# A change to a kernel

A Trainium2 kernel in Tile for eight cores. Each change is traced through the code before it is run; then its result is given, and at the end why.

## The inputs

From the reference program:

~~~python
kernel_name = 'mk_macaron_d1_jaxref_r8_19b785'
_drawn_inputs = setup_float32
def setup_float32(seed: int=0):
    np.random.seed(seed)
    _w = jnp.asarray
    def _L0_attn_setup():
        import jax, jax.numpy as jnp
        from jax import lax
        import numpy as np
        D_MODEL, D_INNER, D_STATE, D_CONV, DT_RANK = (128, 256, 16, 4, 64)
        B, L = (2, 128)
        key = jax.random.key(0)
        ks = jax.random.split(key, 10)
        s = lambda *sh: 1.0 / np.sqrt(sh[0])
        return {'x': jax.random.normal(ks[0], (B, L, D_MODEL), jnp.float32), 'W_in': jax.random.normal(ks[1], (D_MODEL, 2 * D_INNER), jnp.float32) * s(D_MODEL), 'conv_w': jax.random.normal(ks[2], (D_INNER, D_CONV), jnp.float32) * s(D_CONV), 'conv_b': jax.random.normal(ks[3], (D_INNER,), jnp.float32) * 0.1, 'W_x': jax.random.normal(ks[4], (D_INNER, DT_RANK + 2 * D_STATE), jnp.float32) * s(D_INNER), 'W_dt': jax.random.normal(ks[5], (DT_RANK, D_INNER), jnp.float32) * s(DT_RANK), 'b_dt': jax.random.uniform(ks[6], (D_INNER,), jnp.float32, -4.0, -2.0), 'A_log': jnp.log(jnp.broadcast_to(jnp.arange(1, D_STATE + 1, dtype=jnp.float32), (D_INNER, D_STATE))), 'D_param': jnp.ones((D_INNER,), jnp.float32), 'W_out': jax.random.normal(ks[7], (D_INNER, D_MODEL), jnp.float32) * s(D_INNER)}
    _L0_attn_in = _L0_attn_setup()
    def _L0_ffn_setup():
        import jax, jax.numpy as jnp
        import numpy as np
        B, S, H = (2, 128, 128)
        E, F = (8, 512)
        GATE_TEMP = 0.1
        key = jax.random.key(0)
        ks = jax.random.split(key, 6)
        s_h = 1.0 / np.sqrt(H)
        s_f = 1.0 / np.sqrt(F)
        return {'hidden_states': jax.random.normal(ks[0], (B, S, H), dtype=jnp.float32), 'w_router': jax.random.normal(ks[1], (H, E), dtype=jnp.float32) * s_h, 'w_gating': jax.random.normal(ks[2], (H, E), dtype=jnp.float32) * s_h, 'w_gate': jax.random.normal(ks[3], (E, H, F), dtype=jnp.float32) * s_h, 'w_up': jax.random.normal(ks[4], (E, H, F), dtype=jnp.float32) * s_h, 'w_down': jax.random.normal(ks[5], (E, F, H), dtype=jnp.float32) * s_f}
    _L0_ffn_in = _L0_ffn_setup()
    _d = {'L0_attn_x': _L0_attn_in['x'], 'L0_attn_W_in': _L0_attn_in['W_in'], 'L0_attn_conv_w': _L0_attn_in['conv_w'], 'L0_attn_conv_b': _L0_attn_in['conv_b'], 'L0_attn_W_x': _L0_attn_in['W_x'], 'L0_attn_W_dt': _L0_attn_in['W_dt'], 'L0_attn_b_dt': _L0_attn_in['b_dt'], 'L0_attn_A_log': _L0_attn_in['A_log'], 'L0_attn_D_param': _L0_attn_in['D_param'], 'L0_attn_W_out': _L0_attn_in['W_out'], 'L0_ffn_w_router': _L0_ffn_in['w_router'], 'L0_ffn_w_gating': _L0_ffn_in['w_gating'], 'L0_ffn_w_gate': _L0_ffn_in['w_gate'], 'L0_ffn_w_up': _L0_ffn_in['w_up'], 'L0_ffn_w_down': _L0_ffn_in['w_down']}
    _x0 = _d['L0_attn_x']
    _d['L0_attn_x'] = jax.random.normal(jax.random.fold_in(jax.random.key(0), 1), (4, 1024, 128), dtype=_x0.dtype)
    del _x0
    return _d
def setup_float32(seed=0):
    import zlib
    import numpy as np
    out = dict(_drawn_inputs(seed))
    spreads = {'L0_attn_D_param': (1.0, 0.2)}
    factors = {}
    for name, (base, spread) in spreads.items():
        noise = np.random.default_rng([zlib.crc32(name.encode()), seed]).standard_normal(out[name].shape)
        drawn = base * np.exp(spread * noise) if base else spread * noise
        out[name] = jnp.asarray(drawn.astype(out[name].dtype))
    for name, factor in factors.items():
        out[name] = (out[name] * factor).astype(out[name].dtype)
    return out
def setup_inputs():
    return {k: jnp.asarray(v).astype(jnp.bfloat16) for k, v in setup_float32(0).items()}
~~~

## The kernel

This version passes the check below.

~~~python
import functools
import math
import concourse.bass as bass
import concourse.tile as tile
from concourse import mybir
from concourse.libnrt import (
    TRN2_NUM_CORES_PER_NODE,
    PhysicalAddress,
    get_dma_mask_from_physical,
    logical_to_physical_core_id,
)
BF = mybir.dt.bfloat16
F32 = mybir.dt.float32
AF = mybir.ActivationFunctionType
OP = mybir.AluOpType
AX = mybir.AxisListType
ET = mybir.EngineType
NODE = TRN2_NUM_CORES_PER_NODE
NE, H, F, DI, NS = 8, 128, 512, 256, 16
NCH = 2
TC = 512
TO = 256
BOTH = ("core_a", "core_b")
def input_shard_spec():
    return {
        "L0_attn_x": (BOTH, None, None),
        "L0_attn_W_dt": (None, "hbm"),
        "L0_attn_b_dt": ("hbm",),
        "L0_attn_A_log": ("hbm", None),
        "L0_attn_D_param": ("hbm",),
    }
@functools.cache
def _phys(base, r, node_id_4):
    return logical_to_physical_core_id(base + r, node_id_4, trn_type="TRN2")
def _route(arm, to_rank, skip=0, count=16):
    base = arm.logical - arm.logical % 8
    dst = _phys(base, to_rank, arm.node_id_4)
    full = get_dma_mask_from_physical(int(arm) % NODE, dst)
    eng = [e for e in range(16) if full >> e & 1 and not skip >> e & 1][:count]
    assert len(eng) == count, (eng, count)
    mask = sum(1 << e for e in eng)
    return PhysicalAddress.from_phys(dst), mask
def _transfer(arm, to_rank, src, dst, sem, skip=0, count=8):
    pa, mask = _route(arm, to_rank, skip, count)
    return bass.RemoteDMATransfer(
        dma_engine_mask=mask,
        srcs=[src],
        dsts=[bass.Dst(dst, rid=pa.rid, pnc=pa.pnc, write_sem=sem.sem)],
        alu_op=bass.HOSTGEN_ALU_COPY,
    ), mask
def kernel(tc: tile.TileContext, ins: dict, outs: list) -> None:
    nc = tc.nc
    out = outs[0]
    I = {k.replace("L0_attn_", "").replace("L0_ffn_", ""): v for k, v in ins.items()}
    from contextlib import ExitStack
    with ExitStack() as es:
        P1 = es.enter_context(tc.sbuf_pool(name="const", bufs=1))
        silu_load = P1.tile([128, 3], F32, name="silu_load")
        W2 = es.enter_context(tc.sbuf_pool(name="work", bufs=2))
        W3 = es.enter_context(tc.sbuf_pool(name="work3", bufs=3))
        WA = es.enter_context(tc.sbuf_pool(name="decay", bufs=6))
        W4 = es.enter_context(tc.sbuf_pool(name="work4", bufs=4))
        WD = es.enter_context(tc.sbuf_pool(name="diags", bufs=7))
        PS = es.enter_context(tc.psum_pool(name="ps", bufs=2))
        PS1 = es.enter_context(tc.psum_pool(name="ps1", bufs=1))
        XN = [P1.tile([128, 16 + TC], BF, name=f"XN{c}") for c in range(NCH)]
        Y = [P1.tile([128, 2, TO], BF, name=f"Y{c}") for c in range(NCH)]
        G = [P1.tile([128, 8, 2 * H], BF, name=f"G{c}") for c in range(NCH)]
        for c in range(NCH):
            nc.gpsimd.memset(XN[c][:, 0:16], 0.0)
            nc.vector.memset(G[c][:].rearrange("p r f -> p (r f)").bitcast(F32), 0.0)
        cc = es.enter_context(
            tc.collective(
                replica_groups=[list(range(8))],
                shared_outs=[*(t[:] for t in XN), *(t[:] for t in Y), *(t[:] for t in G)],
                sems=3 * NCH,
            )
        )
        sem_x, sem_y, sem_g = cc.sems[0:NCH], cc.sems[NCH:2 * NCH], cc.sems[2 * NCH:3 * NCH]
        es.enter_context(tc.manual_schedule(engines={ET.Activation, ET.Pool, ET.PE}))
        pid = nc.sync.partition_id()
        hb = nc.sync.snap(pid % 2)
        xin = P1.tile([128, NCH, 2 * H], BF, name="xin")
        xv = I["x"][:, :, :].rearrange("b (c h p j) d -> (b h) p c (j d)", c=NCH, h=2, p=128, j=2)
        nc.sync.dma_start(out=xin[:], in_=xv[bass.ds(hb, 1), :, :, :].rearrange("h p c f -> p (h c) f"))
        wr = P1.tile([128, 2, NE], BF, name="wr")
        nc.scalar.dma_start(out=wr[:, 0, :], in_=I["w_router"][:, :])
        nc.scalar.dma_start(out=wr[:, 1, :], in_=I["w_gating"][:, :])
        wg = P1.tile([128, NE, F], BF, name="wg")
        wu = P1.tile([128, NE, F], BF, name="wu")
        wd = P1.tile([128, NE, 4, H], BF, name="wd")
        for e0, e1 in ((0, 1), (1, 2), (2, 4), (4, 8)):
            nc.sync.dma_start(out=wg[:, e0:e1, :], in_=I["w_gate"][e0:e1, :, :].rearrange("e h f -> h e f"))
            nc.sync.dma_start(out=wu[:, e0:e1, :], in_=I["w_up"][e0:e1, :, :].rearrange("e h f -> h e f"))
            nc.scalar.dma_start(
                out=wd[:, e0:e1].rearrange("p e c h -> p e (c h)"),
                in_=I["w_down"][e0:e1, :, :].rearrange("e (p c) h -> p e (c h)", c=4),
            )
        ohb = nc.sync.snap(1 - hb)
        win = P1.tile([128, 3, 128], BF, name="win")
        wiv = I["W_in"][:, :].rearrange("h (q d) -> q h d", d=128)
        cwv = I["conv_w"][:, :].rearrange("(q d) k -> q (d k)", q=2)
        cwb = P1.tile([128, 2, 128, 4], BF, name="cwb")
        cb = P1.tile([1, 2, 128], BF, name="cb")
        cbc = P1.tile([128, 2], BF, name="cbc")
        cbv = I["conv_b"][:].rearrange("(q d) -> q d", q=2)
        wx = P1.tile([128, 2, 96], BF, name="wx")
        wxv = I["W_x"][:, :].rearrange("(q d) c -> q d c", q=2)
        for i, r in ((0, hb), (1, ohb)):
            nc.sync.dma_start(out=win[:, i, :], in_=wiv[bass.ds(r, 1), :, :].rearrange("q h d -> h (q d)"))
            nc.sync.dma_start(
                out=cwb[:, i].rearrange("p d k -> p (d k)"),
                in_=cwv[bass.ds(r, 1), :].rearrange("q f -> (q f)").partition_broadcast(128),
            )
            nc.sync.dma_start(out=cb[:, i, :], in_=cbv[bass.ds(r, 1), :])
            nc.sync.dma_start(out=cbc[:, i:i + 1], in_=cbv[bass.ds(r, 1), :].rearrange("q d -> d q"))
            nc.sync.dma_start(out=wx[:, i, :], in_=wxv[bass.ds(r, 1), :, :].rearrange("q d c -> d (q c)"))
        nc.sync.dma_start(
            out=win[:, 2, :], in_=wiv[bass.ds(nc.sync.snap(hb + 2), 1), :, :].rearrange("q h d -> h (q d)")
        )
        wdt = P1.tile([64, 128], BF, name="wdt")
        nc.sync.dma_start(out=wdt[:], in_=I["W_dt"][:, :])
        bdt = P1.tile([128, 1], BF, name="bdt")
        nc.sync.dma_start(out=bdt[:], in_=I["b_dt"][:].rearrange("(d o) -> d o", o=1))
        alog = P1.tile([128, NS], BF, name="alog")
        nc.sync.dma_start(out=alog[:], in_=I["A_log"][:, :])
        dpb = P1.tile([128, 1], BF, name="dpb")
        nc.sync.dma_start(out=dpb[:], in_=I["D_param"][:].rearrange("(d o) -> d o", o=1))
        wo = P1.tile([128, 2, H], BF, name="wo")
        nc.sync.dma_start(out=wo[:], in_=I["W_out"][:, :].rearrange("(s d) h -> d s h", s=2))
        mhalf = P1.tile([128, 4], F32, name="mhalf")
        nc.gpsimd.memset(mhalf[:], -0.5)
        ident = P1.tile([128, 128], BF, name="ident")
        nc.gpsimd.memset(ident[:], 1.0)
        nc.gpsimd.affine_select(
            out=ident[:], in_=ident[:], pattern=[[1, 128]], compare_op=OP.is_equal, fill=0.0,
            base=0, channel_multiplier=-1,
        )
        base = P1.tile([128, 2, 2, NE], F32, name="base")
        nc.gpsimd.memset(base[:, :, 0], math.e)
        nc.gpsimd.memset(base[:, :, 1], math.exp(10.0))
        ones = P1.tile([1, TC], BF, name="ones")
        nc.gpsimd.memset(ones[:], 1.0)
        def diag(out, in_, n):
            nc.gpsimd.affine_select(
                out=out, in_=in_.unsqueeze(2).to_broadcast([128, n, 128]),
                pattern=[[0, n], [1, 128]], compare_op=OP.is_equal, fill=0.0, base=0, channel_multiplier=-1,
            )
        nc.scalar.activation(silu_load[:, 0:1], mhalf[:, 0:1], AF.Exp)
        def busy(lhs, rhs, n, cols):
            for i in range(n):
                nc.tensor.matmul(warm[:, 0:cols], lhs, rhs, start=True, stop=True)
        warm = PS1.tile([128, TC], F32, name="warm", tag="py")
        busy(ident[:], ident[:].unsqueeze(1).to_broadcast([128, 2, 128]), 22, 256)
        K = {}
        def variance(X):
            st = W2.tile([128, 2, 6], F32, name="st")
            mv = W2.tile([128, 2, 2], F32, name="mv")
            for j in range(2):
                nc.vector.bn_stats(st[:, j], X[:, j])
                nc.vector.bn_aggr(mv[:, j], st[:, j])
            ve = W2.tile([128, 2], F32, name="ve")
            nc.vector.tensor_scalar(ve[:], mv[:, :, 1], 1e-5, None, op0=OP.add)
            return mv, ve
        def rstd(V):
            rs = W2.tile([128, 2], F32, name="rs")
            nc.gpsimd.tensor_tensor(rs[:], V[1][:], mhalf[:, 0:2], op=OP.pow)
            return V[0], rs
        def normalize(X, V):
            mv, rs = V
            xn = W3.tile([128, 2, H], BF, name="xn")
            for j in range(2):
                nc.vector.tensor_scalar(
                    xn[:, j], X[:, j], mv[:, j, 0:1], rs[:, j:j + 1], op0=OP.subtract, op1=OP.mult
                )
            return xn
        def chain(shape, dt, name):
            if K.get("free"):
                return PS1.tile(shape, dt, name=name, tag="py")
            return PS.tile(shape, dt, name=name, tag="m")
        def transposed(xn):
            pt = chain([128, 2, 128], BF, "pt")
            for j in range(2):
                nc.tensor.transpose(pt[:, j], xn[:, j], ident[:])
            return pt
        def flip(P):
            P["pt"] = transposed(P["xn"])
        def flipped(P):
            P["xT"] = W2.tile([128, 2, 128], BF, name="xT")
            nc.vector.tensor_copy(P["xT"][:], P["pt"][:])
        def logits(P):
            xT = P["xT"]
            pl = chain([128, 2, 2, NE], F32, "pl")
            for j in range(2):
                nc.tensor.matmul(pl[:, j], xT[:, j], wr[:], start=True, stop=True)
            P["pl"] = pl
        def exponents(P):
            pl = P["pl"]
            mx = W2.tile([128, 2, 2], F32, name="mx")
            nc.vector.tensor_reduce(mx[:], pl[:], axis=AX.X, op=OP.max)
            lg = W2.tile([128, 2, 2, NE], F32, name="lg")
            nc.vector.tensor_tensor(
                lg[:], pl[:], mx[:].unsqueeze(3).to_broadcast([128, 2, 2, NE]), op=OP.subtract
            )
            P["lg"] = lg
        def exps(P, on_pool=False):
            lg = P["lg"]
            P["ex"] = ex = W2.tile([128, 2, 2, NE], F32, name="ex")
            if on_pool:
                nc.gpsimd.tensor_tensor(ex[:], base[:], lg[:], op=OP.pow)
            else:
                nc.scalar.activation(ex[:, :, 0], lg[:, :, 0], AF.Exp)
                nc.scalar.activation(ex[:, :, 1], lg[:, :, 1], AF.Exp, scale=10.0)
        def weigh(P):
            ex = P["ex"]
            sm = W2.tile([128, 2, 2], F32, name="sm")
            nc.vector.tensor_reduce(sm[:], ex[:], axis=AX.X, op=OP.add)
            pp = W2.tile([128, 2, NE], F32, name="pp")
            nc.vector.tensor_tensor(pp[:], ex[:, :, 0], ex[:, :, 1], op=OP.mult)
            sp = W2.tile([128, 2], F32, name="sp")
            nc.vector.tensor_reduce(sp[:], pp[:], axis=AX.X, op=OP.add)
            ss = W2.tile([128, 2], F32, name="ss")
            nc.vector.tensor_tensor(ss[:], sm[:, :, 0], sm[:, :, 1], op=OP.mult)
            nc.vector.scalar_tensor_tensor(ss[:], ss[:], 1e-9, sp[:], op0=OP.mult, op1=OP.add)
            rc = W2.tile([128, 2], F32, name="rc")
            nc.vector.reciprocal(rc[:], ss[:])
            cw = W2.tile([128, NE, 2], F32, name="cw")
            nc.vector.scalar_tensor_tensor(
                cw[:].rearrange("p e j -> p j e"), pp[:], 0.5, rc[:].unsqueeze(2).to_broadcast([128, 2, NE]),
                op0=OP.mult, op1=OP.mult,
            )
            raw = P["R"]
            dc = W2.tile([128, NE - 2, 2, 128], BF, name="dc")
            for ep in range(raw // 2, NE // 2):
                diag(
                    dc[:, 2 * ep - raw:2 * ep + 2 - raw].rearrange("p e j t -> p (e j) t"),
                    cw[:, 2 * ep:2 * ep + 2].rearrange("p e j -> p (e j)"), 4,
                )
            P["xe"] = W2.tile([128, NE - 2, TO], BF, name="xe")
            P.update(dc=dc, cw=cw)
        def scale(P, ep):
            raw = P["R"]
            if raw > 2:
                pb = PS1.tile([128, 2, 2, 128], F32, name="pb", tag="py")
            else:
                pb = PS.tile([128, 2, 2, 128], F32, name="pb", tag="m")
            for k in range(2):
                for j in range(2):
                    nc.tensor.matmul(pb[:, k, j], P["xn"][:, j], P["dc"][:, 2 * ep + k - raw, j], start=True, stop=True)
            P["pb", ep] = pb
        def scaled(P, ep):
            raw = P["R"]
            nc.scalar.copy(
                P["xe"][:, 2 * ep - raw:2 * ep + 2 - raw, :], P["pb", ep][:].rearrange("p k j t -> p k (j t)")
            )
        def ffn(P, X, hooks):
            xf = P["xT"][:].rearrange("p j t -> p (j t)")
            P["X"] = X
            hidden = {}
            raw = P["R"]
            def down(i):
                e, cp = divmod(i, 2)
                if i == 0:
                    P["both"] = PS1.tile([128, 2, 2, H], F32, name="acc")
                    P["acc"] = P["both"][:, 0]
                    P["raw", 0] = P["both"][:, 1]
                if 1 <= e < min(raw, 3) and cp == 0:
                    P["raw", e] = PS.tile([128, 2, H], F32, name="raw", tag="m")[:]
                if e == 3:
                    P["raw", 3] = P["both"][:, 1]
                to, first, last = (P["raw", e], e, e) if e < raw else (P["acc"], raw, NE - 1)
                for k in range(2):
                    c = 2 * cp + k
                    for j in range(2):
                        nc.tensor.matmul(
                            to[:, j], hidden[i][:, k, j * 128:(j + 1) * 128], wd[:, e, c, :],
                            start=(e == first and c == 0 and j == 0), stop=(e == last and c == 3 and j == 1),
                        )
            for i in range(2 * NE):
                e, cp = divmod(i, 2)
                for f in hooks.get(i, ()):
                    f()
                g = PS.tile([128, 2, TO], F32, name="g")
                u = PS.tile([128, 2, TO], F32, name="u")
                for k in range(2):
                    wsl = slice(2 * cp + k, F, 4)
                    nc.tensor.matmul(g[:, k], wg[:, e, wsl], xf, start=True, stop=True)
                for k in range(2):
                    wsl = slice(2 * cp + k, F, 4)
                    nc.tensor.matmul(
                        u[:, k], wu[:, e, wsl], xf if e < raw else P["xe"][:, e - raw, :], start=True, stop=True
                    )
                sg = W4.tile([128, 2, TO], BF, name="sg")
                nc.scalar.activation(sg[:], g[:], AF.Silu)
                hh = W4.tile([128, 2, TO], BF, name="hh")
                nc.vector.tensor_tensor(hh[:], u[:], sg[:], op=OP.mult)
                hidden[i] = hh
                if i >= 2:
                    down(i - 2)
                yield
            for i in (2 * NE - 2, 2 * NE - 1):
                down(i)
                yield
        def fold(P, e):
            R = W2.tile([128, 2, H], F32, name="XR")
            for j in range(2):
                nc.vector.scalar_tensor_tensor(
                    R[:, j], P["raw", e][:, j], P["cw"][:, e, j:j + 1], P["X"][:, j], op0=OP.mult, op1=OP.add
                )
            P["X"] = R[:]
        def back(P, R):
            nc.vector.tensor_tensor(R[:], P["acc"], P["X"], op=OP.add)
        def send_x(c, xn2):
            pt = transposed(xn2)
            xs = W2.tile([128, TO], BF, name="xs")
            nc.vector.tensor_copy(xs[:].rearrange("h (p j) -> h j p", j=2), pt[:])
            for arm in tc.SwitchCoreId([ET.Pool]):
                r = arm.logical % 8
                at = 16 + (r % 2) * TO
                t1, m1 = _transfer(arm, r, xs[:], XN[c][:, at:at + TO], sem_x[c])
                t2, m2 = _transfer(arm, r ^ 1, xs[:], XN[c][:, at:at + TO], sem_x[c], skip=m1)
                cc.remote_dma_fused([t1, t2])
        def mamba_setup():
            Aneg = P1.tile([128, NS], F32, name="Aneg")
            af = P1.tile([128, NS], F32, name="af")
            nc.gpsimd.tensor_copy(af[:], alog[:])
            nc.gpsimd.tensor_tensor(Aneg[:], base[:, 0, 0, 0:1].to_broadcast([128, NS]), af[:], op=OP.pow)
            nc.gpsimd.tensor_scalar(Aneg[:], Aneg[:], -1.0, None, op0=OP.mult)
            cbf = P1.tile([128, 2], F32, name="cbf")
            nc.gpsimd.tensor_copy(cbf[:], cbc[:])
            bdtf = P1.tile([128, 1], F32, name="bdtf")
            nc.gpsimd.tensor_copy(bdtf[:], bdt[:])
            diagD = P1.tile([128, 128], BF, name="diagD")
            nc.gpsimd.tensor_tensor(diagD[:], ident[:], dpb[:, 0:1].to_broadcast([128, 128]), op=OP.mult)
            wh = P1.tile([128, 3, 128], BF, name="wh")
            nc.gpsimd.tensor_scalar(wh[:], win[:], 0.5, None, op0=OP.mult)
            cbh = P1.tile([1, 2, 128], BF, name="cbh")
            nc.gpsimd.tensor_scalar(cbh[:], cb[:], 0.5, None, op0=OP.mult)
            wk = P1.tile([128, 2, 4, 128], BF, name="wk")
            for i in range(2):
                for k in range(4):
                    nc.gpsimd.tensor_tensor(wk[:, i, k, :], wh[:, i, :], cwb[:, i, :, k], op=OP.mult)
            K.update(Aneg=Aneg, bdtf=bdtf, diagD=diagD, wh=wh, cbh=cbh, cbf=cbf, wk=wk)
        def dt_weights():
            pw = PS.tile([64, 2, 128], BF, name="pw", tag="m")
            for i in range(2):
                nc.tensor.transpose(pw[:, i], wx[:, i, 0:64], ident[:])
            K["wxT"] = P1.tile([64, 2, 128], BF, name="wxT")
            nc.vector.tensor_copy(K["wxT"][:], pw[:])
        def dt_weights2():
            wxT = K["wxT"]
            pv = PS.tile([128, 2, 128], F32, name="pv", tag="m")
            for i in range(2):
                nc.tensor.matmul(pv[:, i], wxT[:, i], wdt[:], start=True, stop=True)
            wc = P1.tile([128, 2, 128], BF, name="wc")
            nc.vector.tensor_copy(wc[:], pv[:])
            K.update(wc=wc)
        def silu2(out, p, by_tanh, bias=0.0):
            if by_tanh:
                th = W2.tile([128, TC], BF, name="th")
                nc.scalar.activation(th[:], p[:], AF.Tanh)
                nc.vector.scalar_tensor_tensor(out, th[:], 1.0, p[:], op0=OP.add, op1=OP.mult)
            else:
                nc.scalar.activation(out, p[:], AF.Silu, scale=2.0, bias=bias)
        def prefix(c, S):
            xc = P1.tile([128, 2, TC], BF, name=f"xc{c}")
            sz = P1.tile([128, TC], BF, name=f"sz{c}")
            bc = P1.tile([128, 32, 4], BF, name=f"bc{c}")
            S.update(xc=xc, sz=sz, bc=bc, dg={})
            T = {}
            def arrive():
                cc.wait_inc(sem_x[c], 16, acquire=[XN[c][:, 16:16 + TC]])
                if c + 1 < NCH:
                    nc.gpsimd.tensor_copy(XN[c + 1][:, 13:16], XN[c][:, 16 + TC - 3:16 + TC])
            def conv(i, k0, k1):
                if k0 == 0:
                    T[i] = PS.tile([128, TC], F32, name="pc", tag="m")
                    if c:
                        nc.tensor.matmul(T[i][:], K["cbh"][:, i], ones[:], start=True, stop=False)
                for k in range(k0, k1):
                    nc.tensor.matmul(
                        T[i][:], K["wk"][:, i, k, :], XN[c][:, 13 + k:13 + k + TC],
                        start=(c == 0 and k == 0), stop=(k == 3),
                    )
            def act(i):
                silu2(xc[:, i], T[i], c > 0, 0.0 if c else K["cbf"][:, i:i + 1])
            def z():
                T[2] = PS.tile([128, TC], F32, name="pz", tag="m")
                nc.tensor.matmul(T[2][:], K["wh"][:, 2], XN[c][:, 16:16 + TC], start=True, stop=True)
            def actz():
                silu2(sz[:], T[2], False)
            def project_bc():
                pbc = PS.tile([128, 4, 32], F32, name="pbc", tag="m")
                for j in range(4):
                    for i in range(2):
                        nc.tensor.matmul(
                            pbc[:, j], xc[:, i, j * 128:(j + 1) * 128], wx[:, i, 64:96], start=(i == 0), stop=(i == 1)
                        )
                nc.vector.tensor_copy(bc[:].rearrange("p n j -> p j n"), pbc[:])
            def project_dt():
                S["pdt"] = PS.tile([128, TC], F32, name="pdt", tag="m")
                for i in range(2):
                    nc.tensor.matmul(S["pdt"][:], K["wc"][:, i], xc[:, i], start=(i == 0), stop=(i == 1))
            return {
                "arrive": arrive, "a": lambda: conv(0, 0, 2), "b": lambda: conv(0, 2, 4), "z": z, "actz": actz,
                "c": lambda: conv(1, 0, 2), "d": lambda: conv(1, 2, 4), "act0": lambda: act(0), "act1": lambda: act(1),
                "bc": project_bc, "dt": project_dt,
            }
        def bcdiag(S, k):
            dg = WD.tile([128, 2, 2, 4, 128], BF, name="dg")
            for w in range(2):
                diag(
                    dg[:, w].rearrange("p n j t -> p (n j) t"),
                    S["bc"][:, 16 * w + 2 * k:16 * w + 2 * k + 2, :].rearrange("p n j -> p (n j)"), 8,
                )
            S["dg"][k] = dg
        def steps(c, S):
            dt = P1.tile([128, TC], F32, name=f"dt{c}")
            nc.scalar.activation(dt[:], S["pdt"][:], AF.Softplus, bias=K["bdtf"][:, 0:1])
            dtx = W2.tile([128, TC], BF, name="dtx")
            nc.vector.tensor_tensor(dtx[:], dt[:], S["xc"][:, 0], op=OP.mult)
            S.update(dt=dt, dtx=dtx, dA={})
        def flip_dtx(c, S):
            ptx = PS.tile([128, 4, 128], BF, name="ptx", tag="m")
            for j in range(4):
                nc.tensor.transpose(ptx[:, j], S["dtx"][:, j * 128:(j + 1) * 128], ident[:])
            dtxT = P1.tile([128, 4, 128], BF, name=f"dtxT{c}")
            nc.vector.tensor_copy(dtxT[:], ptx[:])
            S["dtxT"] = dtxT
        def decay(S, n):
            dA = WA.tile([128, TC], F32, name="dA")
            nc.scalar.activation(dA[:], S["dt"][:], AF.Exp, scale=K["Aneg"][:, n:n + 1])
            S["dA"][n] = dA
        LEAD = 4
        def inputs(S, n):
            pb = PS.tile([128, 4, 128], F32, name="pB", tag="g")
            for j in range(4):
                nc.tensor.matmul(pb[:, j], S["dtxT"][:, j], S["dg"][n // 2][:, 0, n % 2, j], start=True, stop=True)
            S["pB", n] = pb
        def outputs(S, n):
            for j in range(4):
                nc.tensor.matmul(
                    S["py"][:, j * 128:(j + 1) * 128], S["hT", n][:, j], S["dg"][n // 2][:, 1, n % 2, j], start=False,
                    stop=(n == NS - 1 and j == 3),
                )
        def skip(c, S):
            S["py"] = PS1.tile([128, TC], F32, name="py", tag="py" if c else "acc")
            nc.tensor.matmul(S["py"][:], K["diagD"][:], S["xc"][:, 0], start=True, stop=False)
        def scans(hooks):
            inputs(S[0], 0)
            skip(0, S[0])
            for m in range(NCH * NS):
                c, n = divmod(m, NS)
                if n == 0:
                    S[c]["h"] = {}
                for f in hooks.get(m, ()):
                    f()
                if m + 1 < NCH * NS:
                    inputs(S[(m + 1) // NS], (m + 1) % NS)
                if c + 1 < NCH:
                    hc = P1.tile([128, TC], BF, name=f"h{c}_{n}")
                else:
                    hc = W3.tile([128, TC], BF, name="hc")
                S[c]["h"][n] = hc
                nc.vector.tensor_tensor_scan(
                    out=hc[:], data0=S[c]["dA"].pop(n)[:],
                    data1=S[c].pop(("pB", n))[:].rearrange("p j t -> p (j t)"),
                    initial=S[c - 1]["h"][n][:, TC - 1:TC] if c else 0.0, op0=OP.mult, op1=OP.add,
                )
                ph = PS.tile([128, 4, 128], BF, name="ph", tag="u")
                for j in range(4):
                    nc.tensor.transpose(ph[:, j], hc[:, j * 128:(j + 1) * 128], ident[:])
                if n + LEAD < NS:
                    decay(S[c], n + LEAD)
                hT = W4.tile([128, 4, 128], BF, name="hT")
                nc.scalar.copy(hT[:], ph[:])
                S[c]["hT", n] = hT
                if m >= 2:
                    outputs(S[(m - 2) // NS], (m - 2) % NS)
        def gate_y(S):
            S["yg"] = W2.tile([128, TC], BF, name="yg")
            nc.vector.tensor_tensor(S["yg"][:], S["py"][:], S["sz"][:], op=OP.mult)
        def send_y(c, S):
            yg = S["yg"]
            for arm in tc.SwitchCoreId([ET.Pool]):
                r = arm.logical % 8
                hbs = r % 2
                t1, m1 = _transfer(arm, r, yg[:, hbs * TO:(hbs + 1) * TO], Y[c][:, hbs], sem_y[c])
                t2, m2 = _transfer(arm, r ^ 1, yg[:, (1 - hbs) * TO:(2 - hbs) * TO], Y[c][:, hbs], sem_y[c], skip=m1)
                cc.remote_dma_fused([t1, t2])
        X2 = [P1.tile([128, 2, H], F32, name=f"X2_{c}") for c in range(NCH)]
        def project(c, X1):
            cc.wait_inc(sem_y[c], 16, acquire=[Y[c][:]])
            po = chain([128, 2, H], F32, "po")
            for j in range(2):
                for s in range(2):
                    nc.tensor.matmul(po[:, j], Y[c][:, s, j:TO:2], wo[:, s], start=(s == 0), stop=(s == 1))
            nc.vector.tensor_tensor(X2[c][:], po[:], X1[:], op=OP.add)
        ov = out[:, :, :].rearrange("b (c h p j) d -> c h p b (j d)", c=NCH, h=2, p=128, j=2)
        def send_out(c, P):
            X3 = P1.tile([128, 2, H], BF, name=f"X3_{c}")
            back(P, X3)
            for arm in tc.SwitchCoreId([ET.Pool]):
                r = arm.logical % 8
                t1, _ = _transfer(arm, 0, X3[:].rearrange("p j d -> p (j d)"), G[c][:, r], sem_g[c], count=8)
                cc.remote_dma_fused([t1])
        def store(c):
            for arm in tc.SwitchCoreId([ET.Pool]):
                if arm.logical % 8 == 0:
                    cc.wait_inc(sem_g[c], 8 * 8, acquire=[G[c][:]])
            gv = G[c][:].rearrange("p (b h) f -> h p b f", h=2)
            nc.sync.dma_start(out=ov[c, 0], in_=gv[0])
            (nc.scalar if c == NCH - 1 else nc.sync).dma_start(out=ov[c, 1], in_=gv[1])
        xin4 = xin[:].rearrange("p c (j d) -> p c j d", j=2)
        X1 = [P1.tile([128, 2, H], F32, name=f"X1_{c}") for c in range(NCH)]
        S = [{}, {}]
        def at(f, *args):
            return functools.partial(f, *args)
        def run(gen, n=18):
            for _ in range(n):
                next(gen, None)
        def silu_table(i):
            nc.scalar.activation(silu_load[:, i:i + 1], mhalf[:, 0:1], AF.Silu)
        P = [{"R": 2}, {"R": 2}, {"R": 2}, {"R": 4}]
        ordered = ExitStack()
        ordered.enter_context(tc.manual_schedule(engines={ET.DVE}))
        V = [variance(xin4[:, c]) for c in range(NCH)]
        V = [rstd(v) for v in V]
        P[0]["xn"] = normalize(xin4[:, 0], V[0])
        flip(P[0])
        flipped(P[0])
        logits(P[0])
        exponents(P[0])
        exps(P[0])
        silu_table(1)
        weigh(P[0])
        def second():
            P[1]["xn"] = normalize(xin4[:, 1], V[1])
            flip(P[1])
            flipped(P[1])
        def second_logits():
            logits(P[1])
            exponents(P[1])
        f1a = ffn(P[0], xin4[:, 0], {
            1: [second], 2: [at(scale, P[0], 1), second_logits], 3: [at(scaled, P[0], 1), at(exps, P[1], True)],
            4: [at(scale, P[0], 2)], 5: [at(scaled, P[0], 2), at(fold, P[0], 0)], 6: [at(scale, P[0], 3)],
            7: [at(scaled, P[0], 3), at(fold, P[0], 1)], 9: [mamba_setup], 11: [dt_weights], 13: [dt_weights2],
            15: [at(weigh, P[1])],
        })
        run(f1a, 2)
        busy(ident[:], P[0]["xT"][:].rearrange("p j t -> p (j t)"), 4, 256)
        run(f1a, 14)
        pre = prefix(0, S[0])
        N = {}
        def residual(c):
            back(P[c], X1[c])
            N["v", c] = variance(X1[c])
        def norm2(c):
            N[c] = normalize(X1[c], rstd(N["v", c]))
        f1b = ffn(P[1], xin4[:, 1], {
            0: [at(scale, P[1], 1)], 1: [at(scaled, P[1], 1)], 2: [at(residual, 0)],
            3: [at(norm2, 0), at(scale, P[1], 2)], 4: [at(scaled, P[1], 2), at(fold, P[1], 0)],
            5: [lambda: send_x(0, N[0])], 6: [at(scale, P[1], 3), at(fold, P[1], 1)],
            7: [at(scaled, P[1], 3)], 8: [pre["arrive"], pre["a"]], 9: [pre["b"], pre["c"]],
            10: [pre["d"], pre["act0"]], 11: [pre["act1"], pre["z"]],
            12: [pre["actz"], pre["bc"]], 13: [at(bcdiag, S[0], 0)], 14: [at(bcdiag, S[0], 1), pre["dt"]],
            15: [at(bcdiag, S[0], 2)],
        })
        run(f1b, 1)
        run(f1a, 1)
        run(f1b, 1)
        run(f1a, 1)
        run(f1b, 14)
        ordered.close()
        steps(0, S[0])
        run(f1b, 2)
        flip_dtx(0, S[0])
        residual(1)
        bcdiag(S[0], 3)
        for n in range(LEAD):
            decay(S[0], n)
        norm2(1)
        bcdiag(S[0], 4)
        pre = prefix(1, S[1])
        def f2_residual(c):
            project(c, X1[c])
            N["f", c] = variance(X2[c])
        def f2_rstd(c):
            N["f", c] = rstd(N["f", c])
        def f2_norm(c):
            P[2 + c]["xn"] = normalize(X2[c][:], N["f", c])
        scans({
            3: [lambda: send_x(1, N[1]), at(bcdiag, S[0], 5)], 4: [at(bcdiag, S[0], 6)],
            5: [at(bcdiag, S[0], 7), pre["arrive"], pre["a"]], 6: [pre["b"]], 7: [pre["act0"], pre["c"]],
            8: [pre["d"]], 9: [pre["act1"]], 11: [pre["bc"], at(bcdiag, S[1], 0)],
            12: [pre["dt"], at(steps, 1, S[1]), at(bcdiag, S[1], 1)],
            13: [at(decay, S[1], 0)], 14: [at(decay, S[1], 1), at(bcdiag, S[1], 2)],
            15: [at(flip_dtx, 1, S[1]), at(decay, S[1], 2), at(decay, S[1], 3)],
            16: [at(skip, 1, S[1]), at(bcdiag, S[1], 3)], 18: [at(gate_y, S[0]), at(send_y, 0, S[0]), at(bcdiag, S[1], 4)],
            20: [at(bcdiag, S[1], 5)], 21: [at(f2_residual, 0)], 22: [at(f2_rstd, 0), at(f2_norm, 0), at(bcdiag, S[1], 6)],
            24: [at(bcdiag, S[1], 7)], 26: [at(flip, P[2]), at(flipped, P[2])], 27: [at(logits, P[2]), at(exponents, P[2])],
            29: [at(exps, P[2]), at(weigh, P[2]), at(silu_table, 2)],
        })
        K["free"] = True
        ordered = tc.manual_schedule(engines={ET.DVE})
        es.enter_context(ordered)
        def early(c):
            send_out(c, P[2 + c])
        f2a = ffn(P[2], X2[0][:], {
            0: [pre["z"], pre["actz"]],
            1: [at(outputs, S[1], NS - 2), at(outputs, S[1], NS - 1), at(gate_y, S[1]), at(send_y, 1, S[1])],
            2: [at(scale, P[2], 1)], 3: [at(scaled, P[2], 1)],
            4: [at(scale, P[2], 2), at(fold, P[2], 0), at(f2_residual, 1), at(f2_rstd, 1)], 5: [at(scaled, P[2], 2), at(f2_norm, 1)],
            6: [at(scale, P[2], 3), at(fold, P[2], 1), at(flip, P[3]), at(flipped, P[3])],
            7: [at(scaled, P[2], 3), at(logits, P[3]), at(exponents, P[3]), at(exps, P[3], True)],
        })
        run(f2a, 16)
        f2b = ffn(P[3], X2[1][:], {
            2: [at(early, 0)], 3: [at(weigh, P[3])], 5: [at(fold, P[3], 0), at(scale, P[3], 2)],
            6: [at(fold, P[3], 1), at(scaled, P[3], 2)], 7: [at(scale, P[3], 3)],
            8: [at(scaled, P[3], 3), at(fold, P[3], 2)], 10: [at(fold, P[3], 3)],
            9: [at(store, 0)],
        })
        run(f2b, 1)
        run(f2a, 1)
        run(f2b, 1)
        run(f2a, 1)
        run(f2b)
        send_out(1, P[3])
        store(1)
~~~

## The check

Each version is built for the chip and then run in the instruction-level simulator with its race detector on. The run must end, and the outputs must be finite and agree with the reference within bounds. A version can fail by a data race, a semaphore race, a deadlock, NaN or inf, wrong values, a read of memory that it has not written, or a refusal by the build. The simulator fills memory that was never written with NaN and refuses most reads of bytes that still belong to an earlier tile. Tile gives a tile its slot at its first write; tiles of one tag take their slots in the order in which the code first writes them, while other ready work may be reordered; a deadlock over slots is found when the kernel is built. The race detector takes semaphore waits and drains, with what follows from them, as order. Queue order serves between TensorE's matmuls and transposes, except in the row-tile case below; on another engine it does not order a compute instruction's write after an earlier compute instruction's read, whatever the distance. It also counts as data races, when nothing orders them, two engines on one PSUM bank and 32-partition quadrant, reads included; two matmuls from different row tiles of one tiling mode into one bank and quadrant; and two Pool instructions in which different Q7 cores both read or both write the same 16 partitions, the cores being counted from each operand's start partition. A wait on an engine's compute instruction covers its earlier compute instructions. Most reads of SBUF or PSUM bytes last written under another tensor's name are refused, padding included.

## Change 1, to the kernel above

~~~diff
--- before.py
+++ after.py
@@ -151,7 +151,7 @@
             for i in range(n):
                 nc.tensor.matmul(warm[:, 0:cols], lhs, rhs, start=True, stop=True)
         warm = PS1.tile([128, TC], F32, name="warm", tag="py")
-        busy(ident[:], ident[:].unsqueeze(1).to_broadcast([128, 2, 128]), 22, 256)
+        busy(ident[:], ident[:].unsqueeze(1).to_broadcast([128, 2, 128]), 27, 256)
         K = {}
         def variance(X):
             st = W2.tile([128, 2, 6], F32, name="st")
@@ -302,11 +302,11 @@
                 down(i)
                 yield
         def fold(P, e):
+            T = W2.tile([128, 2, H], F32, name="XT")
+            for j in range(2):
+                nc.scalar.activation(T[:, j], P["raw", e][:, j], AF.Copy, scale=P["cw"][:, e, j:j + 1])
             R = W2.tile([128, 2, H], F32, name="XR")
-            for j in range(2):
-                nc.vector.scalar_tensor_tensor(
-                    R[:, j], P["raw", e][:, j], P["cw"][:, e, j:j + 1], P["X"][:, j], op0=OP.mult, op1=OP.add
-                )
+            nc.gpsimd.tensor_tensor(R[:], T[:], P["X"], op=OP.add)
             P["X"] = R[:]
         def back(P, R):
             nc.vector.tensor_tensor(R[:], P["acc"], P["X"], op=OP.add)
@@ -521,34 +521,37 @@
                 next(gen, None)
         def silu_table(i):
             nc.scalar.activation(silu_load[:, i:i + 1], mhalf[:, 0:1], AF.Silu)
-        P = [{"R": 2}, {"R": 2}, {"R": 2}, {"R": 4}]
+        P = [{"R": 2}, {"R": 4}, {"R": 4}, {"R": 4}]
         ordered = ExitStack()
         ordered.enter_context(tc.manual_schedule(engines={ET.DVE}))
         V = [variance(xin4[:, c]) for c in range(NCH)]
         V = [rstd(v) for v in V]
+        def more(n):
+            busy(ident[:], ident[:].unsqueeze(1).to_broadcast([128, 2, 128]), n, 256)
         P[0]["xn"] = normalize(xin4[:, 0], V[0])
         flip(P[0])
+        more(3)
         flipped(P[0])
         logits(P[0])
+        more(8)
         exponents(P[0])
         exps(P[0])
         silu_table(1)
+        P[1]["xn"] = normalize(xin4[:, 1], V[1])
+        flip(P[1])
         weigh(P[0])
+        flipped(P[1])
         def second():
-            P[1]["xn"] = normalize(xin4[:, 1], V[1])
-            flip(P[1])
-            flipped(P[1])
-        def second_logits():
             logits(P[1])
             exponents(P[1])
         f1a = ffn(P[0], xin4[:, 0], {
-            1: [second], 2: [at(scale, P[0], 1), second_logits], 3: [at(scaled, P[0], 1), at(exps, P[1], True)],
+            2: [at(scale, P[0], 1), second], 3: [at(scaled, P[0], 1), at(exps, P[1], True)],
             4: [at(scale, P[0], 2)], 5: [at(scaled, P[0], 2), at(fold, P[0], 0)], 6: [at(scale, P[0], 3)],
             7: [at(scaled, P[0], 3), at(fold, P[0], 1)], 9: [mamba_setup], 11: [dt_weights], 13: [dt_weights2],
-            15: [at(weigh, P[1])],
+            14: [at(weigh, P[1])],
         })
         run(f1a, 2)
-        busy(ident[:], P[0]["xT"][:].rearrange("p j t -> p (j t)"), 4, 256)
+        more(9)
         run(f1a, 14)
         pre = prefix(0, S[0])
         N = {}
@@ -558,11 +561,10 @@
         def norm2(c):
             N[c] = normalize(X1[c], rstd(N["v", c]))
         f1b = ffn(P[1], xin4[:, 1], {
-            0: [at(scale, P[1], 1)], 1: [at(scaled, P[1], 1)], 2: [at(residual, 0)],
-            3: [at(norm2, 0), at(scale, P[1], 2)], 4: [at(scaled, P[1], 2), at(fold, P[1], 0)],
-            5: [lambda: send_x(0, N[0])], 6: [at(scale, P[1], 3), at(fold, P[1], 1)],
-            7: [at(scaled, P[1], 3)], 8: [pre["arrive"], pre["a"]], 9: [pre["b"], pre["c"]],
-            10: [pre["d"], pre["act0"]], 11: [pre["act1"], pre["z"]],
+            2: [at(residual, 0)], 3: [at(norm2, 0)], 4: [at(fold, P[1], 0), at(scale, P[1], 2)],
+            5: [at(scaled, P[1], 2), lambda: send_x(0, N[0])], 6: [at(fold, P[1], 1), at(scale, P[1], 3)],
+            7: [at(scaled, P[1], 3)], 8: [at(fold, P[1], 2), pre["arrive"], pre["a"]], 9: [pre["b"], pre["c"]],
+            10: [at(fold, P[1], 3), pre["d"], pre["act0"]], 11: [pre["act1"], pre["z"]],
             12: [pre["actz"], pre["bc"]], 13: [at(bcdiag, S[0], 0)], 14: [at(bcdiag, S[0], 1), pre["dt"]],
             15: [at(bcdiag, S[0], 2)],
         })
@@ -598,8 +600,8 @@
             15: [at(flip_dtx, 1, S[1]), at(decay, S[1], 2), at(decay, S[1], 3)],
             16: [at(skip, 1, S[1]), at(bcdiag, S[1], 3)], 18: [at(gate_y, S[0]), at(send_y, 0, S[0]), at(bcdiag, S[1], 4)],
             20: [at(bcdiag, S[1], 5)], 21: [at(f2_residual, 0)], 22: [at(f2_rstd, 0), at(f2_norm, 0), at(bcdiag, S[1], 6)],
-            24: [at(bcdiag, S[1], 7)], 26: [at(flip, P[2]), at(flipped, P[2])], 27: [at(logits, P[2]), at(exponents, P[2])],
-            29: [at(exps, P[2]), at(weigh, P[2]), at(silu_table, 2)],
+            24: [at(bcdiag, S[1], 7)], 25: [at(flip, P[2]), at(flipped, P[2])], 26: [at(logits, P[2]), at(exponents, P[2])],
+            28: [at(exps, P[2]), at(weigh, P[2]), at(silu_table, 2)],
         })
         K["free"] = True
         ordered = tc.manual_schedule(engines={ET.DVE})
@@ -609,14 +611,14 @@
         f2a = ffn(P[2], X2[0][:], {
             0: [pre["z"], pre["actz"]],
             1: [at(outputs, S[1], NS - 2), at(outputs, S[1], NS - 1), at(gate_y, S[1]), at(send_y, 1, S[1])],
-            2: [at(scale, P[2], 1)], 3: [at(scaled, P[2], 1)],
-            4: [at(scale, P[2], 2), at(fold, P[2], 0), at(f2_residual, 1), at(f2_rstd, 1)], 5: [at(scaled, P[2], 2), at(f2_norm, 1)],
-            6: [at(scale, P[2], 3), at(fold, P[2], 1), at(flip, P[3]), at(flipped, P[3])],
-            7: [at(scaled, P[2], 3), at(logits, P[3]), at(exponents, P[3]), at(exps, P[3], True)],
+            3: [at(scale, P[2], 2)], 4: [at(scaled, P[2], 2), at(scale, P[2], 3), at(fold, P[2], 0)],
+            5: [at(scaled, P[2], 3), at(f2_residual, 1), at(f2_rstd, 1)], 6: [at(fold, P[2], 1), at(f2_norm, 1)],
+            7: [at(flip, P[3]), at(flipped, P[3])], 8: [at(fold, P[2], 2), at(logits, P[3]), at(exponents, P[3]), at(exps, P[3], True)],
+            10: [at(fold, P[2], 3)],
         })
         run(f2a, 16)
         f2b = ffn(P[3], X2[1][:], {
-            2: [at(early, 0)], 3: [at(weigh, P[3])], 5: [at(fold, P[3], 0), at(scale, P[3], 2)],
+            2: [at(early, 0)], 3: [at(weigh, P[3])], 4: [at(fold, P[3], 0)], 5: [at(scale, P[3], 2)],
             6: [at(fold, P[3], 1), at(scaled, P[3], 2)], 7: [at(scale, P[3], 3)],
             8: [at(scaled, P[3], 3), at(fold, P[3], 2)], 10: [at(fold, P[3], 3)],
             9: [at(store, 0)],
~~~

### Trace

1. The hunks, in the diff's order.
- Warm-up count 22 to 27: matmuls into `warm` (PS1, tag "py").
- `fold`: an ACT `activation` with AF.Copy reads PSUM raw into a new W2 tile "XT" (F32, 1 KiB, two slots). A Pool `tensor_tensor` adds `P["X"]` into "XR".
- `P`: R goes from 2,2,2,4 to 2,4,4,4. This moves `pb` of P[1] and P[2] from tag "m" to "py" and alters the groups in `both`.
- `more(n)` issues further `busy` calls. P[1]'s normalize, flip and flipped move ahead of f1a, and `second` now holds only logits and exponents.
- f1b's hooks: the `scale(P[1], 1)` pair goes, and folds 2 and 3 come in.
- Scan hooks 26, 27, 29 become 25, 26, 28.
- f2a's hooks are rewritten for R=4, and f2b's fold 0 moves from 5 to 4.

2. Warm-up. Does `more` touch `warm` after another "py" tile has been written? The calls are 27, 3, 8 and 9 (after `run(f1a, 2)`). P[0] has R=2, so `pb` in f1a takes "m". The next "py" tile is `scale(P[1], 2)` at f1b trip 4. All `warm` writers come earlier on PE, and nothing reads `warm`.

3. Operands of the new `fold`. ACT reads F32 PSUM and writes F32 SBUF. The scale is `P["cw"][:, e, j:j + 1]`, a [128,1] F32 SBUF operand, the same kind that `decay` passes. The Trainium skill says that an ACTIVATE takes scale as a per-partition pointer, and that copy sits in every table set. Pool gets `T` and `P["X"]`, both in SBUF: `xin4[:, c]` (bf16), `X2[c][:]` or an earlier R, each [128,2,128]. No PSUM reaches Pool. The mix of F32 and bf16 inputs is not ruled out by any printed line; elementwise work there is computed in fp32 by the skill's GPSIMD page. All start at partition 0, so each Q7 core stays on its own 16 partitions.

4. Is T fully written before it is read? The loop j=0,1 writes both halves, and the add follows. Tile supplies the ACT to Pool wait and the Pool to DVE wait for `back`.

5. Slots of XR and XT. With four folds: R0 in slot 0, R1 in slot 1 (reads R0), R2 in slot 0 once R1's add is done, R3 in slot 1 once R2's add is done. T follows the same rhythm. Across blocks: P[0]'s last R is read by `residual(0)` at f1b trip 2, and P[1]'s first fold is at trip 4. P[2]'s last R is read by `early(0)` at f2b trip 2, while P[3]'s fold 0 is at trip 4, moved earlier but still after. No cycle forms.

6. Groups with R=4, on P[1]. down(0), down(1) run at trips 2, 3 into `both[:, 1]`; fold 0 at hook 4. raw1: down(2), down(3) at trips 4, 5; fold 1 at 6. raw2: trips 6, 7; fold 2 at 8. raw3: `P["raw", 3] = P["both"][:, 1]`, trips 8, 9; fold 3 at 10. acc: from down(8) at trip 10 to down(15). Does a start flag damage another open group in that bank? raw0 is complete before raw3's start, and raw3 (down(7), trip 9) is complete before acc's start at e=4. A start clears bits and leaves data, so fold 3 still reads sound values even if acc has begun; Tile also serializes ACT's read and PE's write in one tensor's bank. In each group only c=0, j=0 has start, and the j=1 columns find clear bits and overwrite. f2a has folds at 4, 6, 8, 10: the same table.

7. Does raw3 overwrite raw0 before fold 0 has read it? Fold 0 is traced at hook 4, down(6) at trip 8, so a write-after-read dependency stands; ACT reaches fold 0 with only trip 3's work before it.

8. Scaled experts with R=4. `range(raw // 2, NE // 2)` gives ep 2 and 3, and dc indices 0 to 3. `scaled` fills xe[0:2] at hook 5 (f1b) or 4 (f2a), xe[2:4] at 7 or 5. Trip 8 (e=4) reads xe[0], trip 12 (e=6) reads xe[2]. The removed ep=1 pair would have filled nothing that is now read, since e=2,3 use `xf`. The weight cw carries the 0.5 and is applied once, in the fold or in xe, so values agree.

9. "m" slots. Start: pt0, pl0, then pt1 after `flipped(P[0])` releases pt0. f1a trip 2: pb1 then pl1, needing pl0 (freed by exponents) and pt1 (freed by `flipped(P[1])`). Trip 4: pb2 after `scaled` at 3, raw1 after exponents(P[1]). Trip 6: pb3 after `scaled` 2. f1b: raw1 (4), pt of send_x (5), raw2 (6, raw1 freed by fold 1), pc (8, one freed by the xs copy or fold 2), second pc (9), pz (11), pbc (12), pdt (14). Each release precedes its request.

10. "py" slots. f1b: pb (4, freed 5), pb (6, freed 7). Then `skip(1)` at scan 16, read by gate_y at f2a hook 1. f2a: pb at 3 (freed 4), pb at 4 after that `scaled` (freed 5), po at 5 freed by the X2 add, pt at 7, pl at 8. f2b: pb at 5 and 7. Strictly sequential; within hook 4 the order is `scaled` 2, `scale` 3.

11. "acc". f1b's `both` is first written at trip 2, after `residual(0)` in that trip's hooks has read f1a's acc, whose last down came in the interleave. skip(0) takes "acc" only in scans, after `residual(1)` is traced.

12. Can a fold block behind a remote wait? Pool meets fold 2's add, then arrive's wait, then fold 3's add. ACT's fold 3 needs PE down(7), which follows conv pieces that need arrive; send_x(0) at hook 5 precedes arrive on every core. In f2a, sem_y[1]'s wait at 5 follows send_y at 1. store(0)'s wait at f2b 9 needs only `early` at 2 from all cores. No increment count changed.

13. Moved reads. `second` uses xT written by `flipped(P[1])` beforehand. `weigh(P[1])` at 14 uses ex from hook 3. P[2]: normalize at scan 22, flip 25, logits 26, exps 28; cw comes before f2a's fold at 4. xn(P[1]) has its last reader at f1b trip 6, long before P[2]'s xn is written.

14. Forecast: no fault found. The riskiest new access is ACT's read of `both[:, 1]` against raw3's later write, closed by fold 0 at hook 4 before down(6) at trip 8. The remaining doubt is the builder's view of AF.Copy with a pointer scale and the mixed-dtype Pool add. A pass is expected.

Verdict before the run: it passes the check (chance of passing: 88 in 100).

### Result

The version passed the check.

## Why change 1 passed

A near version deadlocked:

~~~text
concourse.bass_interp.DeadlockException: Deadlock detected!
Tile po_3895 (needed by I-3896, InstMatmult from kernel.py::497) is waiting for a slot of tag 'py' of pool 'ps1' (bufs=1); all of that tag's slots are held by pb_3889.
If the tiles on a line above must be live at the same time, raise bufs= for their tag or give some of them another tag.
Core 0, ins I-3897, InstMatmult from kernel.py::497 deadlocked waiting for instruction I-3896, InstMatmult from kernel.py::497 to start in instruction I-3897
Core 0, ins I-3898, InstMatmult from kernel.py::497 deadlocked waiting for instruction I-3897, InstMatmult from kernel.py::497 to start in instruction I-3898
[cut]
~~~

From that version to this one:

~~~diff
--- before.py
+++ after.py
@@ -612,8 +612,8 @@
             0: [pre["z"], pre["actz"]],
             1: [at(outputs, S[1], NS - 2), at(outputs, S[1], NS - 1), at(gate_y, S[1]), at(send_y, 1, S[1])],
-            4: [at(fold, P[2], 0)],
-            5: [at(scale, P[2], 2), at(f2_residual, 1), at(f2_rstd, 1)], 6: [at(scaled, P[2], 2), at(fold, P[2], 1), at(f2_norm, 1)],
-            7: [at(scale, P[2], 3), at(flip, P[3]), at(flipped, P[3])], 8: [at(scaled, P[2], 3), at(fold, P[2], 2)],
-            9: [at(logits, P[3]), at(exponents, P[3]), at(exps, P[3], True)], 10: [at(fold, P[2], 3)],
+            3: [at(scale, P[2], 2)], 4: [at(scaled, P[2], 2), at(scale, P[2], 3), at(fold, P[2], 0)],
+            5: [at(scaled, P[2], 3), at(f2_residual, 1), at(f2_rstd, 1)], 6: [at(fold, P[2], 1), at(f2_norm, 1)],
+            7: [at(flip, P[3]), at(flipped, P[3])], 8: [at(fold, P[2], 2), at(logits, P[3]), at(exponents, P[3]), at(exps, P[3], True)],
+            10: [at(fold, P[2], 3)],
         })
         run(f2a, 16)
~~~

It holds because the single "py" slot of `PS1` is always freed before it is asked for again. `{"R": 4}` for P[2] moves its `pb` from tag "m" to "py" (`if raw > 2:`). After `K["free"] = True`, `chain` also puts `po`, `pt` and `pl` there, and `bufs=1`.

The line that keeps it right is `5: [at(scaled, P[2], 3), at(f2_residual, 1), at(f2_rstd, 1)]`. `scaled` reads the last `pb` before `project` writes `po`. At hook 4, `scaled(P[2], 2)` likewise comes before `scale(P[2], 3)`.

The near version had `5: [at(scale, P[2], 2), at(f2_residual, 1), ...]`, with `scaled` only at hook 6. Its message says `po_3895` waits for the "py" slot held by `pb_3889`, on `InstMatmult`. PE and ACT keep the code's order there. PE stops at `po`; trip 5's `g` matmuls stand behind it, and ACT's Silu needs `g` and stands before `scaled`, the only reader that frees `pb`. Its hook 7, `scale(P[2], 3)` then `flip(P[3])`, has the same shape (not run; the build stopped at `po`). The rule, one live tile per slot, comes from the message and the code.

On a chip. No chip run of this version is shown, and a pass in the simulator leaves that open.

The trace in hindsight. The forecast was right. Step 10 decided it: `pb` at 3 freed at 4, `pb` at 4 freed at 5, `po` at 5, `pt` at 7, `pl` at 8, all of which recount. It spells out the order inside hook 4 but only notes "freed 5" for the hook where the near version locked.

Step 7, "with only trip 3's work before it", is false for f2a: hook 4 there also puts `scaled(P[2], 2)` on ACT before fold 0. The conclusion stands.

Step 12, "Pool meets fold 2's add, then arrive's wait", has the order right but is loose about the wait: `cc.wait_inc` here executes nothing and holds no engine. What waits on Pool is the `tensor_copy` in `arrive` that reads `XN[0]`; PE's conv reads of `XN[0]` wait for the count too.

The pass settles, for the checker, step 14's doubts on AF.Copy with a pointer scale and step 3's mixed-dtype Pool add.

To carry over. When a change moves a tile to a tag with `bufs=1`, or reorders hooks, list every tile of that tag in code order and check that each one's last reader is issued before the next one's first write. Do this inside a single hook too, where engines follow program order.
